# Graph layers, expert layers and a Laplacian eigen-decomposition over 128 graphs

A Trainium2 kernel in raw Bass, and a series of changes to it. Each change is traced through the code, then its result is given.

The kernel works on 8192 tokens (128 graphs of 64 nodes) in eight pairs of 512-token tiles, and in the same phase reduces a 64-node Laplacian to tridiagonal form in 64 steps. `walk_a` makes the tensor, scalar and vector engines go through one list, `ORDER_A`, once per pair; `FRONT` items run one pair ahead and `ROUTE` items one pair behind. Each step is `h1`, `sq`, `h2`, `fold`, `fcopy`, `turn`: `red` holds the matrix `A`, its product with the step's `H`, and the accumulated transform in slots 0, 1 and 2, while `E` is PSUM bank 7 and `T`, `G`, `HB`, `M` are banks 0 to 6. Engines are ordered by counting semaphores, one per item name; the vector engine orders its own dependent instructions with `link`, which increments a semaphore and waits for that increment. `end_phase` drains the engines that take part and waits until three have arrived.

## The inputs

The reference program's inputs, by name, type and shape:

~~~text
x: float32 [128, 64, 128]
adj: float32 [64, 64]
L0_gnn_w1_loop: float32 [128, 128]
L0_gnn_w1_neigh: float32 [128, 128]
L0_gnn_b1: float32 [128]
L0_gnn_w2_loop: float32 [128, 128]
L0_gnn_w2_neigh: float32 [128, 128]
L0_gnn_b2: float32 [128]
L0_ffn_gate_w: float32 [128, 8]
L0_ffn_gate_b: float32 [8]
L0_ffn_W1: float32 [8, 128, 256]
L0_ffn_b1: float32 [8, 256]
L0_ffn_W2: float32 [8, 256, 128]
L0_ffn_b2: float32 [8, 128]
L1_gnn_W1: float32 [128, 128]
L1_gnn_b1: float32 [128]
L1_gnn_W2: float32 [128, 128]
L1_gnn_b2: float32 [128]
L1_ffn_Wr: float32 [128, 8]
L1_ffn_br: float32 [8]
L1_ffn_W1: float32 [8, 128, 256]
L1_ffn_b1: float32 [8, 256]
L1_ffn_W2: float32 [8, 256, 128]
L1_ffn_b2: float32 [8, 128]
L1_ffn_gamma: float32 [128]
L1_ffn_beta: float32 [128]
~~~

## The kernel

This version passes the check below. Parts that the changes do not touch are left out, as marked.

~~~python
from contextlib import ExitStack
import numpy as np
import concourse.bass as bass
from concourse import mybir
F32 = mybir.dt.float32
BF16 = mybir.dt.bfloat16
ALU = mybir.AluOpType
ACT = mybir.ActivationFunctionType
ET = mybir.EngineType
AX_X = mybir.AxisListType.X
P = 128
GRAPHS, NODES, D = 128, 64, 128
TOKENS = GRAPHS * NODES
BLOCKS = 4
TILE = BLOCKS * P
TILES = TOKENS // TILE
PAIRS = TILES // 2
EXPERTS, HIDDEN = 8, 256
CHUNKS = HIDDEN // P
LN_EPS = 1e-5
CAPACITY = float(-(-TOKENS * 5 // 4 // EXPERTS))
GRAPHS_PER_TILE = TILE // NODES
STEPS = NODES
STEPS_PER_PAIR = STEPS // PAIRS
SECTIONS = 16
ROUNDS = 6
SPAN_LO, SPAN = -0.01, 2.04
TINY_B2 = 1e-36
BIG = 1e18
DEFLATION = 8 * 2.0 ** -24
GROUP = 4
GROUPS = 2 * GRAPHS // GROUP + EXPERTS
RING = 4
AHEAD = 2
SLOTS = GROUPS * GROUP
GCOLS = GROUP * NODES
assert GROUPS % RING == 0 and GRAPHS // GROUP <= GROUPS
CONSTS = {}
# ... lines 39 to 46 left out
KEPT = CONSTS["spread"][0]
N_CONSTS = _at
def constants():
    t = np.zeros((P, N_CONSTS), np.float32)
    p = np.arange(P)
    def put(name, value):
        a, b = CONSTS[name]
        t[:, a:b] = np.asarray(value, np.float32).reshape(P, b - a)
# ... lines 55 to 71 left out
    put("before", p[:, None] < p[None, :])
    put("slots", np.broadcast_to(np.arange(SLOTS), (P, SLOTS)))
    put("spare", np.broadcast_to(GRAPHS + np.arange(SLOTS) % GROUP, (P, SLOTS)))
    put("number", p)
    put("starts", np.broadcast_to(GROUP * np.arange(GROUPS + AHEAD), (P, GROUPS + AHEAD)))
    put("spread", np.broadcast_to(((p[:, None] % 32 == e[None, :]) & (p[:, None] < 96))[:, :, None],
                                  (P, EXPERTS, P)))
    return t
ORDER_A = [(n, int(i)) for n, i in (item.split(":") for item in """
h1:0 T1:0 T1:1 cT1:0 G1:0 cT1:1 G1:1 rA:0 sq:0 cG1:0 cG1:1 h2:0 M1:0 exp:0 x1a:0 fold:0 x1a:1 M1:1
stat1:0 fcopy:0 rB:0 relu1:0 turn:0 relu1:1 B1:0 h1:1 ctok:0 B1:1 ctok:1 G2:0 rB:1 sq:1 G2:1 cG2:0
M2:0 cG2:1 h2:1 rB:2 fold:1 relu2:0 M2:1 fcopy:1 rB:3 turn:1 relu2:1 B2:0 B2:1 h1:2 x1b:0 sq:2 h2:2
x1b:1 fold:2 fcopy:2 stat2:0 turn:2 h1:3 stat2:1 sq:3 h2:3 aggr2:0 fold:3 fcopy:3 aggr2:1 std2:0
turn:3 stat1:1 std2:1 h1:4 inv2:0 sq:4 h2:4 apply2:0 inv2:1 fold:4 T2:0 fcopy:4 rB:4 apply2:1 turn:4
cT2:0 h1:5 gT:0 T2:1 cg:0 logit:0 aggr1:0 sq:5 aggr1:1 std1:0 cT2:1 h2:5 std1:1 logit:1 inv1:0
fold:5 fcopy:5 inv1:1 apply1:0 turn:5 h1:6 apply1:1 sq:6 h2:6 fold:6 fcopy:6 turn:6 h1:7 sq:7 h2:7
fold:7 fcopy:7 turn:7""".split())]
FRONT = ("stat1", "aggr1", "std1", "inv1", "apply1")
ROUTE = ("rA", "exp", "rB", "gT", "cg")
def walk_a(engine, item, begin=lambda where, it: None):
    def body(it, front, route, first):
        for name, i in ORDER_A:
            if name in FRONT:
                if front:
                    item(name, i, it + 1, False)
            elif name in ROUTE:
                if route:
                    item(name, i, it - 1, False)
            else:
                item(name, i, it, first)
    begin("before", 0)
    for name, i in ORDER_A:
        if name in FRONT:
            item(name, i, 0, True)
    begin("first", 0)
    body(0, True, False, True)
    with engine.Fori(1, PAIRS - 1) as it:
        begin("loop", it)
        body(it, True, True, False)
    begin("last", 0)
    body(PAIRS - 1, False, True, False)
    begin("after", 0)
    for name, i in ORDER_A:
        if name in ROUTE:
            item(name, i, PAIRS - 1, False)
UNITS = [(u, e) for u in (0, 1) for e in range(EXPERTS)]
ROWS_PER_UNIT = NODES // len(UNITS)
def build(nc, x, adj, a0, b0, a1, b1, consts, out):
    ctx = ExitStack()
    with ctx:
        def sb(name, shape, dt=F32):
            return ctx.enter_context(nc.sbuf_tensor(name, shape, dt))
        def sem(name):
            return ctx.enter_context(nc.semaphore(name))
        X = sb("X", [P, TOKENS // P, D])
        XT = sb("XT", [P, TOKENS + GCOLS])
# ... lines 128 to 143 left out
        C = sb("C", [P, KEPT])
# ... lines 145 to 151 left out
        A, AH_Q = red[:, 0, :], red[:, 1:3, :]
        H = sb("H", [P, P])
# ... lines 154 to 177 left out
        V = sb("V", [P, 14, NODES])
# ... lines 179 to 191 left out
        bank = [ctx.enter_context(nc.psum_tensor(f"bank{i}", [P, TILE], F32)) for i in range(8)]
        def const(name):
            a, b = CONSTS[name]
            return C[:, a:b]
        ident = const("ident")
        ones = const("ones")
        xd = x.rearrange("(k g) n d -> (g n) k d", g=P // NODES)
        od = out.rearrange("(k g) n d -> (g n) k d", g=P // NODES)
        s = {n: sem(n) for n in (
            "loaded", "x_in", "cleared", "adj_in", "spread_in",
            "prep_pe", "prep_act", "prep_dve", "dve0", "dve1", "dve2", "dve3", "dveA_before", "dveA_first", "dveA_loop", "dveA_last", "dveA_after", "dveB", "dveC", "dveE_first", "dveE_loop", "dveE_last", "phase", "var", "r_exp", "x3",
            "stat1", "aggr1", "std1", "inv1", "apply1", "T1", "G1", "cT1", "cG1", "M1", "relu1", "B1",
            "ctok", "G2", "cG2", "M2", "relu2", "B2", "x1a", "x1b", "stat2", "aggr2", "std2", "inv2",
            "apply2", "T2", "cT2", "logit", "rA", "exp", "rB", "gT", "cg", "h1", "sq", "h2", "fold",
            "fcopy", "turn", "kept_T", "weights", "lo_in", "lo_set",
            "up", "wide_ps", "act", "scaled", "down", "y_sb", "y_ps", "x2", "lo_ps",
            "bias", "started", "x_group", "w_group", "up1", "act1", "scaled1", "down1", "added", "beta1",
            "e_in", "e_T", "e_stat", "e_std", "e_inv", "e_norm", "e_done", "stored0", "stored1",
            "v_pe", "v_dve", "v_act",
            "c_norm", "c_std", "c_stat", "c_agg", "c_aggsb", "c_h", "c_hT", "c_o", "c_osb", "c_y", "c_x3",
            "c_xT", "c_xTsb", "c_sum",
            "r_pe", "r_act", "r_dve")}
        block = ctx.enter_context(nc.Block())
        def numbers(engine, table, at, count, largest):
            return nc.values_load_multi_w_load_instructions(
                table[0:1, bass.ds(at, count)], engines=(engine,), min_val=0, max_val=largest,
                skip_runtime_bounds_check_because="the table is clamped to this range")[1]
        def group_x(i):
            return work[8 + i // 2][:, (i % 2) * GCOLS:(i % 2 + 1) * GCOLS]
        def halves(tile):
            return tile[:, 0:GCOLS], tile[:, GCOLS:2 * GCOLS]
        def tile3(ap):
            return ap.rearrange("p (k d) -> p k d", d=D)
        LOADS = 21
        @block.sync
        def _(sp):
            L = s["loaded"]
# ... lines 229 to 265 left out
        def _(pool):
# ... lines 267 to 273 left out
            nc.gpsimd.memset(b0raw[:], 0.0)
            nc.gpsimd.memset(split[:], 0.0).then_inc(s["cleared"], 1)
            for wa, wb, ba, src in ((W0a, W0b, b0a, b0),
                                    (W1[:, :, 0:HIDDEN], W1[:, :, HIDDEN:2 * HIDDEN]
                                     .rearrange("p e (c d) -> p c e d", d=D), b1a, b1)):
                pool.dma_start(wa, src["W1"].rearrange("e d f -> d e f")).then_inc(s["weights"], 16)
                for c in range(CHUNKS):
                    pool.dma_start(wb[:, c], src["W2"][:, c * P:(c + 1) * P, :].rearrange("e p d -> p e d")) \
                        .then_inc(s["weights"], 16)
                    with nc.allow_non_contiguous_dma("a bias by hidden feature"):
                        pool.dma_start(ba[:, c], src["b1"][:, c * P:(c + 1) * P].rearrange("e p -> p e")) \
                            .then_inc(s["weights"], 16)
            with pool.Fori(0, PAIRS) as it:
                for u in (0, 1):
                    pool.wait_ge(s["cT2"], 2 * it + u + 1)
                    nc.gpsimd.tensor_copy(XT[:, bass.ds((2 * it + u) * TILE, TILE)], work[2 + u][:]) \
                        .then_inc(s["kept_T"], 1)
            pool.wait_ge(s["phase"], 3 * 5)
            beta = wide[:, 2 * D:3 * D]
# ... lines 293 to 312 left out
        T, G, HB = bank[0:2], bank[2:4], bank[4:6]
        M, E = bank[6], bank[7]
        def end_phase(eng, n):
            eng.drain().then_inc(s["phase"], 1)
            eng.wait_ge(s["phase"], 3 * n)
        @block.tensor
        def _(pe):
            def mm(o, l, r, start=True, stop=True):
                return nc.tensor.matmul(o, l, r, start=start, stop=stop)
            def transposes(dst, src):
                for k in range(BLOCKS):
                    last = nc.tensor.transpose(dst[:, k * P:(k + 1) * P], src[:, k * P:(k + 1) * P], ident)
                return last
            pe.wait_ge(s["loaded"], 16 * LOADS)
            pe.wait_ge(s["adj_in"], 32)
            nc.tensor.transpose(T[0][:, 0:P], adjB[:], ident).then_inc(s["prep_pe"], 1)
            pe.wait_ge(s["prep_dve"], 2)
            mm(T[1][:, 0:P], ones, work[0][:, 0:P]).then_inc(s["prep_pe"], 1)
            pe.wait_ge(s["prep_dve"], 3)
            mm(E[:, 0:NODES], const("first_row"), A)
            mm(E[:, 2 * NODES:4 * NODES], ident, red[:, 0:3:2, :]).then_inc(s["turn"], 1)
            end_phase(pe, 1)
            def item(name, i, p, first):
                n = 2 * p + i + 1
                step = p * STEPS_PER_PAIR + i
                if name == "T1":
                    pe.wait_ge(s["apply1"], n)
                    transposes(T[i], work[i]).then_inc(s["T1"], 1)
                elif name == "G1":
                    for k in range(BLOCKS):
                        last = mm(G[i][:, k * P:(k + 1) * P], work[i][:, k * P:(k + 1) * P], adjT[:])
                    last.then_inc(s["G1"], 1)
                elif name == "M1":
                    pe.wait_ge(s["cT1"], n)
                    pe.wait_ge(s["cG1"], n)
                    if not first:
                        pe.wait_ge(s["cg"], p)
                    mm(HB[i][:], gw[:, 0, :], work[2 + i][:], stop=False)
                    mm(HB[i][:], gw[:, 1, :], work[4 + i][:], start=False).then_inc(s["M1"], 1)
                elif name == "B1":
                    pe.wait_ge(s["relu1"], n)
                    transposes(T[i], work[6 + i]).then_inc(s["B1"], 1)
                elif name == "G2":
                    pe.wait_ge(s["ctok"], n)
                    for k in range(BLOCKS):
                        last = mm(G[i][:, k * P:(k + 1) * P], work[8 + i][:, k * P:(k + 1) * P], adjT[:])
                    last.then_inc(s["G2"], 1)
                elif name == "M2":
                    pe.wait_ge(s["cG2"], n)
                    mm(HB[i][:], gw[:, 2, :], work[6 + i][:], stop=False)
                    mm(HB[i][:], gw[:, 3, :], work[4 + i][:], start=False).then_inc(s["M2"], 1)
                elif name == "B2":
                    pe.wait_ge(s["relu2"], n)
                    transposes(T[i], work[8 + i]).then_inc(s["B2"], 1)
                elif name == "T2":
                    pe.wait_ge(s["apply2"], n)
                    transposes(T[i], work[10 + i]).then_inc(s["T2"], 1)
                elif name == "logit":
                    pe.wait_ge(s["cT2"], n)
                    if not first:
                        pe.wait_ge(s["rA"], p)
                    for k in range(BLOCKS):
                        c = (i * BLOCKS + k) * EXPERTS
                        last = mm(M[:, c:c + EXPERTS], work[2 + i][:, k * P:(k + 1) * P], gate_w[:, 0, :])
                    last.then_inc(s["logit"], 1)
                elif name == "gT":
                    pe.wait_ge(s["rB"], p + 1)
                    if type(p) is int:
                        pe.wait_ge(s["relu2"], 2 * PAIRS)
                    else:
                        pe.wait_ge(s["relu2"], 2 * p + 4)
                    for v in (0, 1):
                        for k in range(BLOCKS):
                            last = nc.tensor.transpose(HB[v][:].bitcast(BF16)[0:96, k * P:(k + 1) * P],
                                                       split[:, v * BLOCKS + k, :], identb[:])
                    last.then_inc(s["gT"], 1)
                elif name == "fold":
                    pe.wait_ge(s["h2"], step + 1)
                    mm(E[:, NODES:2 * NODES], red[:, 0:2, :], H[:, 0:NODES]).then_inc(s["fold"], 1)
                elif name == "turn":
                    pe.wait_ge(s["fcopy"], step + 1)
                    mm(E[:, 0:NODES], H[:, 0:1].broadcast_to([P, P]), red[:, 1, :])
                    mm(E[:, 2 * NODES:4 * NODES], H[:], AH_Q).then_inc(s["turn"], 1)
            walk_a(pe, item)
            end_phase(pe, 2)
            def experts(it, Wa, Wb, bias, q, multisect):
                n0 = it * len(UNITS)
                if multisect:
                    pe.wait_ge(s["lo_set"], it + 1)
                    pe.wait_ge(s[q["x2"]], 2 * it + 1)
                    mm(bank[5][:, 0:1], const("twice"), lo[:, 0:1]).then_inc(s["lo_ps"], 1)
                def down(k):
                    u, e = UNITS[k]
                    pe.wait_ge(s[q["scaled"]], n0 + k + 1)
                    for c in range(CHUNKS):
                        last = mm(bank[6 + u][:], Wb[:, c, e, :], work[4 + 2 * (k % 2) + c][:],
                                  start=False, stop=(e == EXPERTS - 1 and c == CHUNKS - 1))
                    if e == EXPERTS - 1:
                        last.then_inc(s[q["down"]], 1)
                def turn(u):
                    pe.wait_ge(s[q["y_sb"]], 2 * it + u + 1)
                    if multisect:
                        pe.wait_ge(s["lo_in"], it + 1)
                    pe.wait_ge(s[q["x2"]], 2 * it + u + 1)
                    transposes(bank[5], work[8 + u]).then_inc(s[q["y_ps"]], 1)
# ... lines 418 to 434 left out
            QB = dict(up="up", act="act", scaled="scaled", down="down", y_sb="y_sb", y_ps="y_ps", x2="x2",
                      wide=True)
            QD = dict(up="up1", act="act1", scaled="scaled1", down="down1", y_sb="y_sb1", y_ps="y_ps1",
                      x2="x3", wide=False)
            def token_bias(it, u):
                for i in range(3):
                    mm(bank[6 + u][:], b0b[:, i, :], gates3[:, bass.ds((2 * it + u) * TILE, TILE)],
                       start=(i == 0), stop=False)
            pe.wait_ge(s["kept_T"], TILES)
            pe.wait_ge(s["weights"], 16 * 2 * (1 + 2 * CHUNKS))
            with pe.Fori(0, ROUNDS + 1) as it:
                experts(it, W0a, W0b, token_bias, QB, True)
            experts(ROUNDS + 1, W0a, W0b, token_bias, QB, False)
            end_phase(pe, 3)
            N = NODES
            q = s["v_pe"]
            def after(n):
                pe.wait_ge(s["v_dve"], n)
            after(1)
            mm(bank[0][:, 0:2 * N], const("upper_half"), V[:, 0:2, :]).then_inc(q, 1)
            mm(bank[1][:, 0:1], ident[:, N - 1:N].broadcast_to([P, P]), probe[:, SECTIONS // 2:SECTIONS // 2 + 1]) \
                .then_inc(q, 1)
            after(3)
            mm(bank[2][0:N, 0:N], V[0:N, 2, :], ident[0:N, 0:N]).then_inc(q, 1)
            after(4)
            mm(bank[3][0:N, 0:N], red[0:N, 2, :], V[0:N, 3, :]).then_inc(q, 1)
            after(5)
            mm(bank[0][0:N, 0:N], lapl[0:N, 0:N], V[0:N, 4, :]).then_inc(q, 1)
            mm(bank[1][0:N, 0:N], V[0:N, 4, :], V[0:N, 4, :]).then_inc(q, 1)
            mm(bank[4][0:N, 0:N], V[0:N, 4, :], ident[0:N, 0:N]).then_inc(q, 1)
            after(6)
            mm(bank[2][0:N, 0:N], V[0:N, 4, :], V[0:N, 5, :]).then_inc(q, 1)
# ... lines 467 to 470 left out
            after(9)
            mm(bank[1][:, 0:P], const("twice")[0:N, :], V[0:N, 9:11, :]).then_inc(q, 1)
            after(10)
            nc.tensor.transpose(bank[2][:, 0:P], adjB[:], ident).then_inc(q, 1)
            end_phase(pe, 4)
            with pe.Fori(0, PAIRS) as it:
# ... lines 477 to 524 left out
            def up(n, i):
                pe.wait_ge(s["x_group"], n + 1)
                pe.wait_ge(s["w_group"], n + 1)
                if type(n) is not int or n >= 2:
                    pe.wait_ge(s["act1"], n - 1)
                for c in range(CHUNKS):
                    last = mm(halves(bank[i % 2])[c], ring[:, i, c * P:(c + 1) * P], group_x(i))
                last.then_inc(s["up1"], 1)
            def down(n, i):
                pe.wait_ge(s["scaled1"], n + 1)
                if type(n) is not int or n >= 2:
                    pe.wait_ge(s["added"], n - 1)
                for c in range(CHUNKS):
                    last = mm(bank[2 + i % 2][:, 0:GCOLS], ring[:, i, HIDDEN + c * P:HIDDEN + (c + 1) * P],
                              halves(work[2 + i % 2])[c], start=(c == 0), stop=(c == CHUNKS - 1))
                last.then_inc(s["down1"], 1)
            def groups(it, first):
                for i in range(RING):
                    n = it * RING + i
                    up(n, i)
                    if i or not first:
                        down(n - 1, (i - 1) % RING)
# ... lines 547 to 551 left out
            def rows(it, first):
                for half in (0, 1):
                    for u in (0, 1):
                        t = 4 * it + 2 * half + u
                        if not first:
                            pe.wait_ge(s["e_norm"], 2 * it + half - 1)
                        pe.wait_ge(s["e_in"], t + 1)
                        transposes(bank[4 + 2 * half + u], work[8 + 2 * half + u]).then_inc(s["e_T"], 1)
# ... lines 560 to 563 left out
        def _(act):
            def copy(o, i):
                return nc.scalar.activation(o, i, ACT.Copy)
# ... lines 567 to 569 left out
            act.wait_ge(s["loaded"], 16 * LOADS)
            copy(sd[:, 0, 1:2], eps).then_inc(s["cg"], 1)
            end_phase(act, 1)
            def item(name, i, p, first):
                n = 2 * p + i + 1
                step = p * STEPS_PER_PAIR + i
                if name in ("std1", "std2"):
                    k = int(name[-1]) - 1
                    act.wait_ge(s["aggr" + name[-1]], n)
                    nc.scalar.activation(sdA[:, k, i, :], mvA[:, k, i, :, 1], ACT.Sqrt, bias=eps) \
                        .then_inc(s[name], 1)
                elif name in ("apply1", "apply2"):
                    k = int(name[-1]) - 1
                    act.wait_ge(s["inv" + name[-1]], n)
                    if k == 0 and not first:
                        act.wait_ge(s["x1a"], n - 2)
                        act.wait_ge(s["G1"], n - 2)
                    for b in range(BLOCKS):
                        last = nc.scalar.activation(work[10 * k + i][:, b * P:(b + 1) * P],
                                                    X[:, bass.ds((2 * p + i) * BLOCKS + b, 1), :],
                                                    ACT.Identity, scale=invA[:, k, i, 0, b:b + 1],
                                                    bias=invA[:, k, i, 1, b:b + 1])
                    last.then_inc(s[name], 1)
                elif name == "cT1":
                    act.wait_ge(s["T1"], n)
                    if not first:
                        act.wait_ge(s["kept_T"], n - 2)
                    copy(work[2 + i][:], T[i][:]).then_inc(s["cT1"], 1)
                elif name in ("cG1", "cG2"):
                    act.wait_ge(s[name[1:]], n)
                    copy(work[4 + i][:], G[i][:]).then_inc(s[name], 1)
                elif name == "relu1":
                    act.wait_ge(s["M1"], n)
                    nc.scalar.activation(work[6 + i][:], HB[i][:], ACT.Relu, bias=gb[:, 0:1]) \
                        .then_inc(s["relu1"], 1)
                elif name == "ctok":
                    act.wait_ge(s["B1"], n)
                    copy(work[8 + i][:], T[i][:]).then_inc(s["ctok"], 1)
                elif name == "relu2":
                    act.wait_ge(s["M2"], n)
                    nc.scalar.activation(work[8 + i][:], HB[i][:], ACT.Relu, bias=gb[:, 1:2]) \
                        .then_inc(s["relu2"], 1)
                elif name == "cT2":
                    act.wait_ge(s["T2"], n)
                    copy(work[2 + i][:], T[i][:]).then_inc(s["cT2"], 1)
                elif name == "exp":
                    act.wait_ge(s["rA"], p + 1)
                    nc.scalar.activation(rt[:, 1, :], rt[:, 0, :], ACT.Exp).then_inc(s["exp"], 1)
                elif name == "cg":
                    act.wait_ge(s["gT"], p + 1)
                    for v in (0, 1):
                        last = copy(gates3[:, bass.ds((2 * p + v) * TILE, TILE)],
                                    HB[v][:].bitcast(BF16)[0:96, 0:TILE])
                    last.then_inc(s["cg"], 1)
                elif name == "sq":
                    act.wait_ge(s["h1"], step + 1)
                    nc.scalar.activation(hs_[:, 7:8], hs_[:, 2:3], ACT.Sqrt).then_inc(s["sq"], 1)
                elif name == "fcopy":
                    act.wait_ge(s["fold"], step + 1)
                    copy(red[:, 1, :], E[:, NODES:2 * NODES]).then_inc(s["fcopy"], 1)
            walk_a(act, item)
            end_phase(act, 2)
# ... lines 632 to 645 left out
            def leave(it, u, q):
                act.wait_ge(s[q["down"]], 2 * it + u + 1)
                copy(work[8 + u][:], bank[6 + u][:]).then_inc(s[q["y_sb"]], 1)
            QB = dict(up="up", act="act", scaled="scaled", down="down", y_sb="y_sb", wide=True)
            QD = dict(up="up1", act="act1", scaled="scaled1", down="down1", y_sb="y_sb1", wide=False)
# ... lines 651 to 656 left out
            with act.Fori(0, PAIRS) as it:
                for what in ("agg", "hid", "xT"):
                    for u in (0, 1):
# ... lines 660 to 670 left out
                        else:
# ... lines 672 to 674 left out
                            act.wait_ge(s["c_xT"], n)
                            copy(XT[:, bass.ds((2 * it + u) * TILE, TILE)], HB[u][:]).then_inc(s["c_xTsb"], 1)
            end_phase(act, 5)
            for k, (o, i) in enumerate(((2, 1), (6, 5), (11, 10))):
                act.wait_ge(s["r_exp"], k + 1)
                nc.scalar.activation(rd[:, o, :], rd[:, i, :], ACT.Exp).then_inc(s["r_act"], 1)
            end_phase(act, 6)
            def weights(expert, i):
                copy(ring[:, i, :].unsqueeze(1), W1[:, bass.ds(expert, 1), :]).then_inc(s["w_group"], 1)
            def groups(it, first):
                for i in range(RING):
# ... lines 686 to 703 left out
            def fixed_place(h, half):
                for u in (0, 1):
                    copy(work[8 + 2 * half + u][:], total_T[:, bass.ds((2 * h + u) * TILE, TILE)]) \
                        .then_inc(s["e_in"], 1)
# ... lines 708 to 731 left out
        def _(dve):
            V_ = nc.vector
            class Link:
                def __init__(self, name, it=0, per=0):
                    self.sem, self.base, self.per, self.n = s[name], it * per, per, 0
                def __call__(self, ins):
                    self.n += 1
                    ins.then_inc(self.sem, 1)
                    dve.wait_ge(self.sem, self.base + self.n)
                def done(self):
                    assert not self.per or self.n == self.per, self.n
            def part(link, at=15):
                V_.tensor_copy(hold[:, at:at + 1], const("eps"))
# ... lines 745 to 754 left out
            def norm_apply(link, dst, src, std, n):
                dve.wait_ge(s[std], n)
                link(V_.reciprocal(sd[:, 1, :], sd[:, 0, :]))
                for k in range(BLOCKS):
                    last = V_.tensor_scalar(dst[:, k, :], src[:, k, :], mv[:, k, 0:1], sd[:, 1, k:k + 1],
                                            ALU.subtract, ALU.mult)
                return last
# ... lines 762 to 786 left out
            link(V_.tensor_scalar(vs[:, 5:6], vs[:, 5:6], vs[:, 6:7], vs[:, 4:5], ALU.mult, ALU.mult))
            V_.tensor_scalar(work[0][:, 0:P], ident, vs[:, 5:6], None, ALU.mult).then_inc(s["prep_dve"], 1)
            link(V_.tensor_scalar(work[1][:, 0:P], ident, vs[:, 3:4], None, ALU.mult))
            link(V_.tensor_tensor(work[1][:, P:2 * P], adjB[:], adjT[:], ALU.add))
            link(V_.scalar_tensor_tensor(work[1][:, 0:P], work[1][:, P:2 * P], -0.5, work[1][:, 0:P],
                                         ALU.mult, ALU.add))
            dve.wait_ge(s["prep_pe"], 2)
            link(V_.scalar_tensor_tensor(lapl[:], work[1][:, 0:P], vs[:, 5:6], T[1][:, 0:P],
                                         ALU.mult, ALU.mult))
            V_.tensor_copy(A, lapl[:, 0:NODES])
            V_.tensor_copy(red[:, 2, :], ident[:, 0:NODES]).then_inc(s["prep_dve"], 1)
            end_phase(dve, 1)
            gate_b = wide[:, 3 * D:3 * D + EXPERTS]
            PB = 2 * BLOCKS
            def by_block(ap):
                return ap.rearrange("p (k e) -> p k e", e=EXPERTS)
            def over_experts(ap):
                return ap.unsqueeze(2).broadcast_to([P, PB, EXPERTS])
            h = [hs_[:, i:i + 1] for i in range(24)]
            alpha, sigma, total, sign, nz, snz, nrm = h[0], h[1], h[2], h[3], h[5], h[6], h[7]
            vv, inv, vcol0, vcol, vsc, nz2 = h[9], h[10], h[11], h[12], h[13], h[15]
            g4 = pairs3[:, 0, :].rearrange("p (k e f) -> p k e f", e=EXPERTS, f=EXPERTS)
            q4 = pairs3[:, 1, :].rearrange("p (k e f) -> p k e f", e=EXPERTS, f=EXPERTS)
            k3 = pairs3[:, 1, :].rearrange("p (k g) -> p k g", g=EXPERTS * EXPERTS)
            scrap = rec[:].rearrange("p i k -> p (i k)")
            assert ORDER_A.index(("turn", 0)) < ORDER_A.index(("rB", 4))
            def take_turned():
                return V_.tensor_copy(red[:, 0:3:2, :], E[:, 2 * NODES:4 * NODES]
                                      .rearrange("p (a n) -> p a n", n=NODES))
            def item(name, i, p, first, link):
                n = 2 * p + i + 1
                step = p * STEPS_PER_PAIR + i
                if name in ("stat1", "x1a", "x1b", "stat2"):
                    xs = X[:, bass.ds((2 * p + i) * BLOCKS, BLOCKS), :]
                k = 0 if name[-1] == "1" else 1
                if name in ("stat1", "stat2"):
                    if k == 0:
                        dve.wait_ge(s["x_in"], 16 * n)
# ... lines 825 to 827 left out
                    last.then_inc(s[name], 1)
                elif name in ("aggr1", "aggr2"):
                    dve.wait_ge(s["stat" + name[-1]], n)
                    part(link, 4 + 2 * k + i)
# ... lines 832 to 839 left out
                elif name == "x1a":
                    dve.wait_ge(s["T1"], n)
                    dve.wait_ge(s["G1"], n)
                    V_.scalar_tensor_tensor(xs, tile3(work[i][:]), 0.5, xs, ALU.mult, ALU.add) \
                        .then_inc(s["x1a"], 1)
                elif name == "x1b":
                    dve.wait_ge(s["B2"], n)
                    dve.wait_ge(s["x1a"], n)
                    V_.scalar_tensor_tensor(xs, tile3(T[i][:]), 0.5, xs, ALU.mult, ALU.add) \
                        .then_inc(s["x1b"], 1)
                    dve.wait_ge(s["x1b"], n)
                elif name == "rA":
                    dve.wait_ge(s["logit"], 2 * p + 2)
                    L = rt[:, 0, :]
                    link(V_.tensor_tensor(by_block(L), by_block(M[:, 0:PB * EXPERTS]),
                                          gate_b.unsqueeze(1).broadcast_to([P, PB, EXPERTS]), ALU.add))
                    link(V_.reduce_max(r1[:, 0, :], by_block(L), AX_X))
                    V_.tensor_tensor(by_block(L), by_block(L), over_experts(r1[:, 0, :]), ALU.subtract) \
                        .then_inc(s["rA"], 1)
                elif name == "rB":
                    p_, rank, cw, rest = (rt[:, j, :] for j in (2, 3, 4, 5))
# ... lines 861 to 863 left out
                    if i == 0:
                        dve.wait_ge(s["exp"], p + 1)
                        link(V_.reduce_sum(r1[:, 1, :], by_block(rt[:, 1, :]), AX_X))
                        link(V_.reciprocal(r1[:, 0, :], r1[:, 1, :]))
# ... lines 868 to 879 left out
                        link(V_.scalar_tensor_tensor(cw, rank, 2.0, p_, ALU.is_lt, ALU.mult))
                    else:
                        link(V_.tensor_copy(split[:, :, 0:8], by_block(cw)))
                        link(V_.tensor_tensor(by_block(rest), by_block(cw), split[:, :, 0:8], ALU.subtract))
                        link(V_.tensor_copy(split[:, :, 32:40], by_block(rest)))
                        link(V_.tensor_tensor(by_block(rest), by_block(rest), split[:, :, 32:40],
                                              ALU.subtract))
                        V_.tensor_copy(split[:, :, 64:72], by_block(rest)).then_inc(s["rB"], 1)
                elif name == "h1":
                    dve.wait_ge(s["turn"], step + 1)
                    link(V_.tensor_tensor(vrow[:, 1:NODES], E[:, 1:NODES],
                                          C[:, bass.ds(CONSTS["strip"][0] + step + 1, NODES - 1)], ALU.mult))
                    V_.tensor_tensor_reduce(out=scrap[:, 0:NODES - 1], in0=vrow[:, 1:NODES],
                                            in1=vrow[:, 1:NODES], scale=1.0, scalar=0.0, op0=ALU.mult,
                                            op1=ALU.add, accum_out=total).then_inc(s["h1"], 1)
                    link(V_.tensor_tensor_reduce(out=scrap[:, NODES:2 * NODES - 2], in0=vrow[:, 2:NODES],
                                                 in1=vrow[:, 2:NODES], scale=1.0, scalar=1e-30,
                                                 op0=ALU.mult, op1=ALU.add, accum_out=sigma))
                    V_.tensor_copy(diag[:, bass.ds(step, 1)], E[:, 0:1])
                    take_turned()
                    V_.tensor_tensor(vcol0, E[:, 2 * NODES:2 * NODES + 1], C[:, bass.ds(CONSTS["below"][0] + step, 1)], ALU.mult)
                    V_.tensor_copy(alpha, vrow[:, 1:2])
                    V_.tensor_scalar(sign, vrow[:, 1:2], 0.0, 2.0, ALU.is_ge, ALU.mult)
                    V_.tensor_scalar(nz2, sigma, 2e-30, -2.0, ALU.is_gt, ALU.mult)
                    link(V_.tensor_scalar(nz, sigma, 2e-30, None, ALU.is_gt))
                    link(V_.scalar_tensor_tensor(snz, sign, -1.0, nz, ALU.add, ALU.mult))
                elif name == "h2":
                    dve.wait_ge(s["sq"], step + 1)
                    link(V_.scalar_tensor_tensor(vrow[:, 1:2], nrm, snz, alpha, ALU.mult, ALU.add))
                    link(V_.scalar_tensor_tensor(vv, vrow[:, 1:2], vrow[:, 1:2], sigma, ALU.mult, ALU.add))
                    V_.reciprocal(inv, vv)
                    V_.scalar_tensor_tensor(offd[:, bass.ds(step, 1)], vrow[:, 1:2], nz, alpha,
                                            ALU.mult, ALU.subtract)
                    link(V_.scalar_tensor_tensor(vcol, const("second"), vrow[:, 1:2], vcol0,
                                                 ALU.mult, ALU.add))
                    link(V_.tensor_scalar(vsc, vcol, inv, nz2, ALU.mult, ALU.mult))
                    V_.scalar_tensor_tensor(H[:, 0:NODES], vrow[:, 1:NODES + 1], vsc, const("turned"),
                                            ALU.mult, ALU.add).then_inc(s["h2"], 1)
            links_a = {}
            def begin(where, it):
                if where == "loop":
                    links_a["now"] = Link("dveA_loop", it - 1, LINKS_A)
                else:
                    links_a["now"] = Link("dveA_" + where)
            walk_a(dve, lambda name, i, p, first: item(name, i, p, first, links_a["now"]), begin)
            N = NODES
            link = Link("dve1")
            dve.wait_ge(s["turn"], STEPS + 1)
            link(take_turned())
            link(V_.tensor_scalar(offd[:], offd[:], -1.0, None, ALU.mult))
            link(V_.tensor_tensor(rec[:, 0:4, :].rearrange("p a b -> p (a b)"), offd[:], offd[:], ALU.mult))
            sq = rec[:, 0:4, :].rearrange("p a b -> p (a b)")
            link(V_.tensor_scalar(sq, sq, TINY_B2, -1.0, ALU.max, ALU.mult))
            V_.tensor_copy(b2n[0:N, 0:N - 1], sq[0:N, 0:N - 1])
            V_.tensor_copy(dcat[0:N, :], diag[0:N, :])
            V_.tensor_copy(b2n[N:P, 0:N - 1], sq[N:P, N - 2::-1])
            V_.memset(lo[:], SPAN_LO).then_inc(s["lo_set"], 1)
            V_.tensor_copy(dcat[N:P, :], diag[N:P, N - 1::-1]).then_inc(s["x2"], 1)
            end_phase(dve, 2)
            def round_begin(link, it):
                dve.wait_ge(s["lo_ps"], it + 1)
                V_.tensor_copy(lo[:, 0:1], bank[5][:, 0:1]).then_inc(s["lo_in"], 1)
                dve.wait_ge(s["lo_in"], it + 1)
                link(V_.tensor_scalar(probe[:], const("iota"), C[:, bass.ds(CONSTS["widths"][0] + it, 1)],
                                      lo[:, 0:1], ALU.mult, ALU.add))
                link(V_.tensor_tensor(piv[:], probe[:].unsqueeze(1).broadcast_to([P, N, SECTIONS]),
                                      dcat[:].unsqueeze(2).broadcast_to([P, N, SECTIONS]), ALU.subtract))
            def sturm_rows(link, k):
                for i in range(k * ROWS_PER_UNIT, (k + 1) * ROWS_PER_UNIT):
                    if i:
                        link(V_.scalar_tensor_tensor(piv[:, i, :], rec[:, i - 1, :], b2n[:, i - 1:i],
                                                     piv[:, i, :], ALU.mult, ALU.add))
                    link(V_.reciprocal(rec[:, i, :], piv[:, i, :]))
            def round_end(link, it):
                link(V_.tensor_scalar(flag[:], piv[:].rearrange("p i k -> p k i"), 0.0, None, ALU.is_gt))
                link(V_.reduce_sum(cnt[:, 0, :], flag[:], AX_X))
                link(V_.tensor_scalar(cnt[:, 1, :], cnt[:, 0, :], const("which"), 0.0, ALU.is_le, ALU.add,
                                      accum_out=lo[:, 1:2]))
                link(V_.tensor_scalar(lo[:, 2:3], lo[:, 1:2], -1.0, None, ALU.add))
                V_.scalar_tensor_tensor(lo[:, 0:1], lo[:, 2:3], C[:, bass.ds(CONSTS["widths"][0] + it, 1)],
                                        lo[:, 0:1], ALU.mult, ALU.add).then_inc(s["lo_set"], 1)
            def add_tile(it, u):
                xs = X[:, bass.ds((2 * it + u) * BLOCKS, BLOCKS), :]
                dve.wait_ge(s["y_ps"], 2 * it + u + 1)
                V_.tensor_tensor(xs, tile3(bank[5][:]), xs, ALU.add).then_inc(s["x2"], 1)
# ... lines 965 to 990 left out
            def give(ins):
                ins.then_inc(s["v_dve"], 1)
# ... lines 993 to 995 left out
            F = [flag[0:N, i, :] for i in range(SECTIONS)]
# ... lines 997 to 1051 left out
            I = ident[0:N, 0:N]
# ... lines 1053 to 1115 left out
            def softmax(src, shifted, exped, dst, k, count=EXPERTS):
                link(V_.reduce_max(one[0], src, AX_X))
                V_.tensor_scalar(shifted, src, one[0], None, ALU.subtract).then_inc(s["r_exp"], 1)
                dve.wait_ge(s["r_act"], k)
            dve.wait_ge(s["r_pe"], 1)
# ... lines 1121 to 1206 left out
            def scale(n, i):
                gate = slot_gate[:, bass.ds(n * GROUP, GROUP)].unsqueeze(1).unsqueeze(3) \
                    .broadcast_to([P, CHUNKS, GROUP, NODES])
                dve.wait_ge(s["act1"], n + 1)
                V_.tensor_tensor(*(w[:].rearrange("p (c g n) -> p c g n", c=CHUNKS, n=NODES)
                                   for w in (work[2 + i % 2], work[i % 2])), gate, ALU.mult) \
                    .then_inc(s["scaled1"], 1)
            def add(n, i, graphs):
                dve.wait_ge(s["down1"], n + 1)
                if type(n) is not int or n:
                    dve.wait_ge(s["added"], n)
                for g, graph in enumerate(graphs):
                    cols = bass.ds(graph * NODES, NODES)
                    last = V_.tensor_tensor(total_T[:, cols], bank[2 + i % 2][:, g * NODES:(g + 1) * NODES],
                                            total_T[:, cols], ALU.add)
                last.then_inc(s["added"], 1)
            def groups(it, first):
                for i in range(RING):
                    n = it * RING + i
                    if i or not first:
                        graphs = numbers(ET.DVE, slot_graph, (n - 1) * GROUP, GROUP, GRAPHS + GROUP - 1)
                    scale(n, i)
                    if i or not first:
                        add(n - 1, (i - 1) % RING, graphs)
# ... lines 1231 to 1248 left out
            def inverses(h, half, link):
                dve.wait_ge(s["e_std"], h + 1)
                link(V_.reciprocal(invE[:, half, 0], sdE[:, half]))
                V_.scalar_tensor_tensor(invE[:, half, 1], mvE[:, half, :, :, 0], -1.0, invE[:, half, 0],
                                        ALU.mult, ALU.mult).then_inc(s["e_inv"], 1)
            def results(h, half, link):
                dve.wait_ge(s["e_norm"], h + 1)
                res = [tile3(work[2 * half + u][:]) for u in (0, 1)]
                V_.tensor_tensor(res[0], res[0], gamma, ALU.mult)
                link(V_.tensor_tensor(res[1], res[1], gamma, ALU.mult))
                for u in (0, 1):
                    V_.tensor_tensor(res[u], res[u], X[:, bass.ds((2 * h + u) * BLOCKS, BLOCKS), :], ALU.add) \
                        .then_inc(s["e_done"], 1)
            def norms(it, first, link):
                for half in (0, 1):
                    h = 2 * it + half
                    stats(h, half, link)
                    if half or not first:
                        results(h - 1, 1 - half, link)
                    inverses(h, half, link)
# ... lines 1269 to 1275 left out
LINKS_A, LINKS_B, LINKS_C, LINKS_E = 82, 133, 14, 8
SQRT_AT = 2
LAYERS = (
# ... lines 1279 to 1283 left out
def kernel(**inputs):
# ... lines 1285 to 1288 left out
    def given(name, array):
        arrays[name] = np.ascontiguousarray(array)
        return nc.dram_tensor(name, arrays[name].shape, F32, kind="ExternalInput").ap()
# ... lines 1292 to 1295 left out
    out = nc.dram_tensor("out", (GRAPHS, NODES, D), F32, kind="ExternalOutput").ap()
# ... lines 1297 to 1299 left out
~~~

## The check

Each version is built for the chip and then run in the instruction-level simulator with its race detector on. The run must end, and the outputs must be finite and agree with the reference within bounds. A version can fail by a data race (a PSUM bank conflict among them), a semaphore race, a deadlock, NaN or inf, wrong values, a read of memory that it has not written, or a refusal by the build. The simulator fills memory that was never written with NaN and refuses most reads of bytes that still belong to an earlier tile.

## Change 1, to the kernel above

~~~diff
--- before.py
+++ after.py
@@ -78,14 +78,14 @@
                                   (P, EXPERTS, P)))
     return t
 ORDER_A = [(n, int(i)) for n, i in (item.split(":") for item in """
-h1:0 T1:0 T1:1 cT1:0 G1:0 cT1:1 G1:1 rA:0 sq:0 cG1:0 cG1:1 h2:0 M1:0 exp:0 x1a:0 fold:0 x1a:1 M1:1
-stat1:0 fcopy:0 rB:0 relu1:0 turn:0 relu1:1 B1:0 h1:1 ctok:0 B1:1 ctok:1 G2:0 rB:1 sq:1 G2:1 cG2:0
-M2:0 cG2:1 h2:1 rB:2 fold:1 relu2:0 M2:1 fcopy:1 rB:3 turn:1 relu2:1 B2:0 B2:1 h1:2 x1b:0 sq:2 h2:2
-x1b:1 fold:2 fcopy:2 stat2:0 turn:2 h1:3 stat2:1 sq:3 h2:3 aggr2:0 fold:3 fcopy:3 aggr2:1 std2:0
-turn:3 stat1:1 std2:1 h1:4 inv2:0 sq:4 h2:4 apply2:0 inv2:1 fold:4 T2:0 fcopy:4 rB:4 apply2:1 turn:4
-cT2:0 h1:5 gT:0 T2:1 cg:0 logit:0 aggr1:0 sq:5 aggr1:1 std1:0 cT2:1 h2:5 std1:1 logit:1 inv1:0
-fold:5 fcopy:5 inv1:1 apply1:0 turn:5 h1:6 apply1:1 sq:6 h2:6 fold:6 fcopy:6 turn:6 h1:7 sq:7 h2:7
-fold:7 fcopy:7 turn:7""".split())]
+h1:0 T1:0 T1:1 cT1:0 G1:0 rA:0 sq:0 G1:1 cT1:1 h2:0 cG1:0 cG1:1 x1a:0 fold:0 M1:0 fcopy:0 x1a:1
+exp:0 stat1:0 turn:0 relu1:0 M1:1 h1:1 rB:0 sq:1 h2:1 B1:0 relu1:1 ctok:0 rB:1 fold:1 B1:1 fcopy:1
+ctok:1 turn:1 G2:0 h1:2 G2:1 cG2:0 rB:2 sq:2 M2:0 cG2:1 h2:2 stat1:1 fold:2 M2:1 fcopy:2 relu2:0
+rB:3 aggr1:0 turn:2 relu2:1 B2:0 h1:3 std1:0 B2:1 x1b:0 sq:3 h2:3 x1b:1 fold:3 fcopy:3 stat2:0
+turn:3 h1:4 stat2:1 sq:4 h2:4 aggr2:0 fold:4 fcopy:4 aggr2:1 std2:0 turn:4 std2:1 h1:5 inv2:0 sq:5
+h2:5 apply2:0 inv2:1 fold:5 aggr1:1 fcopy:5 apply2:1 turn:5 rB:4 T2:0 h1:6 gT:0 std1:1 T2:1 cT2:0
+inv1:0 sq:6 logit:0 cT2:1 h2:6 apply1:0 logit:1 inv1:1 fold:6 fcopy:6 apply1:1 turn:6 h1:7 cg:0 sq:7
+h2:7 fold:7 fcopy:7 turn:7""".split())]
 FRONT = ("stat1", "aggr1", "std1", "inv1", "apply1")
 ROUTE = ("rA", "exp", "rB", "gT", "cg")
 def walk_a(engine, item, begin=lambda where, it: None):
@@ -908,13 +908,13 @@
                     link(V_.scalar_tensor_tensor(vrow[:, 1:2], nrm, snz, alpha, ALU.mult, ALU.add))
                     link(V_.scalar_tensor_tensor(vv, vrow[:, 1:2], vrow[:, 1:2], sigma, ALU.mult, ALU.add))
                     V_.reciprocal(inv, vv)
-                    V_.scalar_tensor_tensor(offd[:, bass.ds(step, 1)], vrow[:, 1:2], nz, alpha,
-                                            ALU.mult, ALU.subtract)
                     link(V_.scalar_tensor_tensor(vcol, const("second"), vrow[:, 1:2], vcol0,
                                                  ALU.mult, ALU.add))
                     link(V_.tensor_scalar(vsc, vcol, inv, nz2, ALU.mult, ALU.mult))
                     V_.scalar_tensor_tensor(H[:, 0:NODES], vrow[:, 1:NODES + 1], vsc, const("turned"),
                                             ALU.mult, ALU.add).then_inc(s["h2"], 1)
+                    V_.scalar_tensor_tensor(offd[:, bass.ds(step, 1)], vrow[:, 1:2], nz, alpha,
+                                            ALU.mult, ALU.subtract)
             links_a = {}
             def begin(where, it):
                 if where == "loop":
~~~

The change replaces the sequence in `ORDER_A` and moves the write of `offd` in `h2` behind the write of `H`. Two things are to be checked: whether the moved write reads `vrow[:, 1:2]`, `nz` and `alpha` before the next `h1` overwrites them, and whether the new sequence keeps `HB` safe between `relu2`, `gT`, `cg` and the next `M1`.

In the moved position the `offd` write stands behind `V_.scalar_tensor_tensor(H[:, 0:NODES], ...)`, which carries the increment of `h2`. Formerly two links, on `vcol` and `vsc`, followed it; now no instruction of `h2` does. `fold:0` waits for `h2` at 1, `fcopy:0` for `fold`, `turn:0` for `fcopy`, and `h1` of step 1 waits for `turn` at 2, setup having given the first. This proves the write of `H` complete, not the instruction after it. The items between, `x1a:0`, `x1a:1` and `stat1:0`, wait on `T1`, `G1` and `x_in`. The linked write of `vrow[:, 1:NODES]` in that `h1` therefore races with the read of `vrow[:, 1:2]`. `alpha` and `nz` are rewritten behind that link, so `vrow` is met first. Whatever the vector FIFO does on a chip, the detector asks for a completion.

`gT` in body `it` waits for `relu2` at `2 * p + 4` with `p = it - 1`, so both tiles' reads of `HB` are done. `cg` waits for `gT`, and the next body's `M1` for `cg` at its pair number, which setup's one increment and all earlier `cg` items make up. `HB` is safe; `vrow` is a data race.

Verdict: it fails with a data race.

Result: the version failed with a data race.

~~~text
RaceCondition: Single-core race (core 0)
WRITE(vrow) without proper synchronization with prior op READ(vrow) which is DVE instruction #71, but this WRITE is only synchronized with DVE instructions through #70.
Prior Instruction I-2865 : DVE TensorScalarPtr out=[dt.float32@offd_set:[[64, 128], [1, 1]]] in=[dt.float32@vrow_set+1:[[65, 128], [1, 1]], dt.float32@hs__set+5:[[24, 128], [1, 1]], dt.float32@hs__set:[[24, 128], [1, 1]]] op0=AluOpType.mult reverse0=False op1=AluOpType.subtract reverse1=False apply_transpose=False is_tensor_scalar_addr=False is_scalar_tensor_tensor=True is_tensor_tensor_scan=False negate_second_output=False 
[cut]
~~~

## Change 2, to the kernel above

~~~diff
--- before.py
+++ after.py
@@ -78,14 +78,14 @@
                                   (P, EXPERTS, P)))
     return t
 ORDER_A = [(n, int(i)) for n, i in (item.split(":") for item in """
-h1:0 T1:0 T1:1 cT1:0 G1:0 cT1:1 G1:1 rA:0 sq:0 cG1:0 cG1:1 h2:0 M1:0 exp:0 x1a:0 fold:0 x1a:1 M1:1
-stat1:0 fcopy:0 rB:0 relu1:0 turn:0 relu1:1 B1:0 h1:1 ctok:0 B1:1 ctok:1 G2:0 rB:1 sq:1 G2:1 cG2:0
-M2:0 cG2:1 h2:1 rB:2 fold:1 relu2:0 M2:1 fcopy:1 rB:3 turn:1 relu2:1 B2:0 B2:1 h1:2 x1b:0 sq:2 h2:2
-x1b:1 fold:2 fcopy:2 stat2:0 turn:2 h1:3 stat2:1 sq:3 h2:3 aggr2:0 fold:3 fcopy:3 aggr2:1 std2:0
-turn:3 stat1:1 std2:1 h1:4 inv2:0 sq:4 h2:4 apply2:0 inv2:1 fold:4 T2:0 fcopy:4 rB:4 apply2:1 turn:4
-cT2:0 h1:5 gT:0 T2:1 cg:0 logit:0 aggr1:0 sq:5 aggr1:1 std1:0 cT2:1 h2:5 std1:1 logit:1 inv1:0
-fold:5 fcopy:5 inv1:1 apply1:0 turn:5 h1:6 apply1:1 sq:6 h2:6 fold:6 fcopy:6 turn:6 h1:7 sq:7 h2:7
-fold:7 fcopy:7 turn:7""".split())]
+h1:0 T1:0 T1:1 cT1:0 G1:0 rA:0 sq:0 G1:1 cT1:1 h2:0 cG1:0 cG1:1 x1a:0 fold:0 M1:0 fcopy:0 x1a:1
+exp:0 stat1:0 turn:0 relu1:0 M1:1 h1:1 rB:0 sq:1 h2:1 B1:0 relu1:1 ctok:0 rB:1 fold:1 B1:1 fcopy:1
+ctok:1 turn:1 G2:0 h1:2 G2:1 cG2:0 rB:2 sq:2 M2:0 cG2:1 h2:2 stat1:1 fold:2 M2:1 fcopy:2 relu2:0
+rB:3 aggr1:0 turn:2 relu2:1 B2:0 h1:3 std1:0 B2:1 x1b:0 sq:3 h2:3 x1b:1 fold:3 fcopy:3 stat2:0
+turn:3 h1:4 stat2:1 sq:4 h2:4 aggr2:0 fold:4 fcopy:4 aggr2:1 std2:0 turn:4 std2:1 h1:5 inv2:0 sq:5
+h2:5 apply2:0 inv2:1 fold:5 aggr1:1 fcopy:5 apply2:1 turn:5 rB:4 T2:0 h1:6 gT:0 std1:1 T2:1 cT2:0
+inv1:0 sq:6 logit:0 cT2:1 h2:6 apply1:0 logit:1 inv1:1 fold:6 fcopy:6 apply1:1 turn:6 h1:7 cg:0 sq:7
+h2:7 fold:7 fcopy:7 turn:7""".split())]
 FRONT = ("stat1", "aggr1", "std1", "inv1", "apply1")
 ROUTE = ("rA", "exp", "rB", "gT", "cg")
 def walk_a(engine, item, begin=lambda where, it: None):
~~~

The change replaces the sequence in `ORDER_A`, from which the tensor, scalar and vector engines take the order of their items, and alters nothing else. Two things are to be checked: whether every wait in the new sequence is on an increment that can be reached without a cycle between engines, and whether each reuse of `T`, `G` and `HB` still follows the last read of the earlier contents.

The tensor, scalar and vector engines walk one list, so no circle can form among them while each wait names an earlier item or body. `kept_T`, for which `cT1` waits, comes from `pool` after the `cT2` of the body before. Per tile, `T1`, `cT1`, `M1`, `relu1`, `B1`, `ctok`, `G2`, `cG2`, `M2`, `relu2`, `B2`, `x1b` stand in that order, with `G1` and `cG1` ahead of `M1`; per step, `h1`, `sq`, `h2`, `fold`, `fcopy`, `turn`. `h1:0` waits on the earlier `turn:7` or on setup, `T1` on the `apply1` of the body before, and `logit` on `rA:0`, earlier in its own body. `gT:0` follows `rB:4` and `relu2:1`.

`T[i]`: `B1` waits for `relu1`, behind `cT1` on the scalar FIFO; `B2` for `relu2`, behind `ctok`; `T2` for `apply2`, which waits for `inv2`, behind `x1b` on the vector engine. The next `T1` follows `logit`, which waited for `cT2`.

`G[i]`: `G2` waits for `ctok`, behind `cG1`, and the next `G1` follows `M2`, which waited for `cG2`. `HB[i]`: `M2` waits for `cG2`, behind `relu1`; `gT` waits for `relu2` at `2 * p + 4`; `M1` waits for `cg` at `p`, being setup's one plus `p - 1` items, and for `cT1`, behind the `relu2` of the body before on the scalar FIFO. Every overwrite follows the last read.

Verdict: it passes the check.

Result: the version passed the check.

## Change 3, to the kernel above

~~~diff
--- before.py
+++ after.py
@@ -391,7 +391,6 @@
                     mm(E[:, NODES:2 * NODES], red[:, 0:2, :], H[:, 0:NODES]).then_inc(s["fold"], 1)
                 elif name == "turn":
                     pe.wait_ge(s["fcopy"], step + 1)
-                    mm(E[:, 0:NODES], H[:, 0:1].broadcast_to([P, P]), red[:, 1, :])
                     mm(E[:, 2 * NODES:4 * NODES], H[:], AH_Q).then_inc(s["turn"], 1)
             walk_a(pe, item)
             end_phase(pe, 2)
~~~

The change removes from `turn` the matmul that writes `E[:, 0:NODES]` and keeps the one that writes `E[:, 2 * NODES:4 * NODES]`. Two things are to be checked: whether the one remaining increment of `turn` per step still orders the reads of `E` in `h1`, and whether `E[:, 0:NODES]` holds the current step's row when `h1` reads it.

The removed matmul carried no increment; the kept one ends in `.then_inc(s["turn"], 1)`. With setup's one, `h1` of step k is released at k + 1 by setup and k `turn` items, after `E[:, 2 * NODES:4 * NODES]` is filled. The next write to `E` is `fold`, which waits for `h2`, behind the reads in `h1`. The order of accesses holds.

`E[:, 0:NODES]` is now filled by setup's `mm(E[:, 0:NODES], const("first_row"), A)` alone. `fold` and `turn` write other columns of the bank, and by the Trainium skill's PSUM page a starting matmul clears written-bits, not data. Every `h1` therefore reads row 0 of the starting `lapl`, masked by `strip`, while `vcol0` takes the current column from `E`.

From step 1 on `H`, which is `turned` plus `vrow` times `vcol * inv * nz2`, is no reflection. `vv` comes from the frozen row and `vcol` grows with the matrix. `fold` and `turn` apply `H` on both sides, so once it exceeds 1, size a goes roughly as a cubed: from 10, 1e3, 1e9, 1e27, 1e81. That passes fp32's 3.4e38 well inside 64 steps, and the product in `E`, bank 7, becomes inf.

Verdict: it produces NaN or inf.

Result: the version produced NaN or inf.

~~~text
NonfiniteError: bank7 has 49 nonfinite elements, 0.59814453125%
~~~

## Change 4, to the kernel above

~~~diff
--- before.py
+++ after.py
@@ -896,8 +896,7 @@
                                                  in1=vrow[:, 2:NODES], scale=1.0, scalar=1e-30,
                                                  op0=ALU.mult, op1=ALU.add, accum_out=sigma))
                     V_.tensor_copy(diag[:, bass.ds(step, 1)], E[:, 0:1])
-                    take_turned()
-                    V_.tensor_tensor(vcol0, E[:, 2 * NODES:2 * NODES + 1], C[:, bass.ds(CONSTS["below"][0] + step, 1)], ALU.mult)
+                    V_.tensor_tensor(vcol0, A[:, 0:1], C[:, bass.ds(CONSTS["below"][0] + step, 1)], ALU.mult)
                     V_.tensor_copy(alpha, vrow[:, 1:2])
                     V_.tensor_scalar(sign, vrow[:, 1:2], 0.0, 2.0, ALU.is_ge, ALU.mult)
                     V_.tensor_scalar(nz2, sigma, 2e-30, -2.0, ALU.is_gt, ALU.mult)
~~~

The change removes the `take_turned` call from `h1` and computes `vcol0` from `A[:, 0:1]` instead of from `E`. Two things are to be checked: whether `A[:, 0:1]` holds the current step's column when `vcol0` is computed, and whether `red[:, 0:3:2, :]` holds the preceding `turn` result when `fold` and `turn` read it.

`A` is `red[:, 0, :]`, filled in setup from `lapl`. `take_turned` in `h1` is what carried `E[:, 2 * NODES:4 * NODES]`, the result of `turn`, into `red[:, 0:3:2, :]`. With the call gone, `A[:, 0:1]` is column 0 of the starting `lapl` at each of the 64 steps. `vrow`, however, still comes from `E[:, 0:NODES]`, which `turn` refreshes. The two agree at step 0; from step 1 on `vcol` and `vrow` belong to different matrices, so the `H` built from them is not a reflection.

`fold` reads `red[:, 0:2, :]` and `turn` reads `AH_Q`, which is `red[:, 1:3, :]`. `fcopy` renews slot 1, but slots 0 and 2 keep `lapl` and the identity through the walk. Each step transforms the starting matrix by its own `H` only, and `diag` and `offd` collect entries of single-step products, not of one running product, so growth does not compound through `A`.

After the walk `take_turned` runs once, behind `turn` at `STEPS + 1`, which is 65. It leaves one step's `H` in `red[:, 2, :]` where 64 belong, and `mm(bank[3][0:N, 0:N], red[0:N, 2, :], V[0:N, 3, :])` uses it. The accesses are all ordered; the values are wrong.

Verdict: it gives wrong values.

Result: the version gave wrong values.

~~~text
output 0 (128, 64, 128): relative error 4.854e+04 (under 2e-2 is asked for); farthest at (90, 61, 102): 2799514.5 for 0.5454083681106567
~~~
